# A change to a kernel

A Trainium2 kernel in raw Bass. Each change is traced through the code before it is run; then its result is given, and at the end why.

## The inputs

The reference program's inputs, by name, type and shape:

~~~text
x: float32 [1, 128, 256]
ctx_1024: float32 [1, 12544, 256]
mask_BxSxS2_bf0: bool [1, 128, 12544]
L0_xattn_Wq: float32 [256, 256]
L0_xattn_bq: float32 [256]
L0_xattn_Wk: float32 [256, 256]
L0_xattn_bk: float32 [256]
L0_xattn_Wv: float32 [256, 256]
L0_xattn_bv: float32 [256]
L0_attn_Wqvk: float32 [256, 768]
L0_attn_Wo: float32 [256, 256]
L0_ffn_w_gate: float32 [768, 256]
L0_ffn_w_up: float32 [768, 256]
L0_ffn_w_down: float32 [256, 768]
~~~

## The kernel

This version passes the check below. Parts that the changes do not touch are left out, as marked.

~~~python
import concourse.bass as bass
from concourse import mybir
from contextlib import ExitStack
H = 16
HD = 16
D = H * HD
Q = 128
SK = 12544
F = 768
P = 128
DC = D // P
KT = SK // P
T = 7
NB = KT // T
BK = T * P
HK = BK // 2
HT = H // DC
PR = H // 2
SLOTS = 3
STRIDE = SLOTS + 1
SR = 96
VW = HD + 1
TILE_ROWS = P // 4
PAIR_ROWS = P // 2
MAX_ROWS = (32, 96)
NG = H // 2
PIECES = 4
UP = (6, 8)
# ... lines 29 to 34 stand in the diff
               ("k", 1, 0), None, ("v", 2), None, ("k", 1, 1), None, ("v", 3), None)
ROOT_GUESS = 1597463007.0
LEAST = -3.0e38
# ... lines 38 to 44 left out
LAG = NG // 2
# ... lines 46 to 51 left out
WARM = (14, 10, 7, 8, 9, 13, 6, 2)
def perceiver_layer(nc: bass.Bass, x_d, ctx_d, maskn_d, maskt_d, wqn_d, wqr_d, bqn_d, bqr_d, wk_d, bk_d, wv_d, bv_d,
                    wqvk_d, wo_d, wgate_d, wup_d, wdown_d, eye_d, headmask_d, pairmask_d, causal_d, out_d):
# ... lines 55 to 62 stand in the diff
        def sb(name, shape, dt=f32):
            return enter(nc.sbuf_tensor(name, shape, dt))
        def sem(name):
            return enter(nc.semaphore(name))
        early = sb("early", [P, 2 * DC * BK + 3 * BK + 2 * T * H * VW])
        ctx_t = early[:, 0:DC * BK]
        staged = early[:, DC * BK:DC * BK + BK].bitcast(bf16).rearrange("p (b h k) -> p b h k", b=2, h=2)
        running_at, o2 = DC * BK + BK, DC * BK + BK + H * HK // 2
        running = early[:, running_at:o2].bitcast(bf16).rearrange("p (h k) -> p h k", h=H)
        v_new = early[:, o2:o2 + 2 * T * H * VW].rearrange("p (b t h w) -> p b t h w", b=2, t=T, h=H)
# ... lines 73 to 83 stand in the diff
        probs = [area[:, n * UP[0] * 2 * Q:(UP[0] + n * UP[1]) * 2 * Q] for area in (middle, late) for n in range(2)]
# ... lines 85 to 91 stand in the diff
        w_hi = sb("w_hi", [P, 2, DC, D], f32r)
        w_lo = sb("w_lo", [P, 2, DC, D], f32r)
        wqvk = sb("wqvk", [P, DC, 3 * D])
# ... lines 95 to 97 left out
        bk = sb("bk", [P, DC])
        bv = sb("bv", [P, D])
        eye = sb("eye", [P, P])
# ... lines 101 to 109 left out
        mask_b = sb("mask_b", [P, 2, BK], bf16)
# ... lines 111 to 115 left out
        xt = sb("xt", [P, DC, Q])
        block_max = sb("block_max", [P, H, 4])
        row_max, run_max = block_max[:, :, 2], block_max[:, :, 3]
        peak = sb("peak", [P, 2])
        stats = sb("stats", [P, 24])
# ... lines 121 to 126 stand in the diff
        w_scale = sb("w_scale", [P, WN // BLOCK])
        w_rec = sb("w_rec", [P, WN // BLOCK])
        ps_a = enter(nc.psum_tensor("ps_a", [P, 7, 512], f32))
        ps_k = enter(nc.psum_tensor("ps_k", [P, 512], f32))
        ps_v = ps_a[:, 6, :]
        UNIT_BANK = (0, UP[0] // 2)
        attended = ps_k[:, :]
        ps_x = ps_a[:, 4, :]
        flipped_banks = (ps_a[:, 4, :], ps_a[:, 5, :], ps_v, ps_k[:, :])
# ... lines 136 to 138 left out
        bk_in, bv_in, causal_in, attn_w_in, ffn_w_in = (
            sem(n) for n in ("bk_in", "bv_in", "causal_in", "attn_w_in", "ffn_w_in"))
        mask_all_in = [sem(f"mask_all_in{i}") for i in range(2)]
        first_in = [sem(f"first_in{i}") for i in range(2)]
        ctx_in = [sem(f"ctx_in{i}") for i in range(2)]
        mask_in = [sem(f"mask_in{i}") for i in range(2)]
        mask_t_in = [sem(f"mask_t_in{i}") for i in range(2)]
# ... lines 146 to 152 stand in the diff
            sem(n) for n in ("consts_set", "row_mask_clear", "rows_ready", "x3_ready", "bias_ready", "eye_spread"))
        ctx_hi_ready, ctx_split, w_split = sem("ctx_hi_ready"), sem("ctx_split"), sem("w_split")
        shared_scored = sem("shared_scored")
# ... lines 156 to 161 stand in the diff
        scored, exp_done, prob_slots_free = (sem(n) for n in ("scored", "exp_done", "prob_slots_free"))
        q_ready, q_projected, q_copied, q_spread = sem("q_ready"), sem("q_projected"), sem("q_copied"), sem("q_spread")
        normed, transposed, transposed_copied = sem("normed"), sem("transposed"), sem("transposed_copied")
# ... lines 165 to 178 left out
        rows_rounded, gate_scale_ready, gate_shifted = sem("rows_rounded"), sem("gate_scale_ready"), sem("gate_shifted")
        last_scale_ready, part_shifted, part_ready, down_done, result_ready = (
            sem(n) for n in ("last_scale_ready", "part_shifted", "part_ready", "down_done", "result_ready"))
# ... lines 182 to 187 stand in the diff
        down_wt = down_w[:, :].rearrange("p (t o) -> p t o", t=FT)
        q2_split = late[:, 0:2 * D].rearrange("p (e m q) -> p e m q", e=2, m=DC)
        k2_t = late[:, H * Q:H * Q + DC * Q].rearrange("p (m k) -> p m k", m=DC)
        v2_sb = late[:, 2304:2304 + H * VW].rearrange("p (h w) -> p h w", h=H)
# ... lines 192 to 194 left out
        qr = v_in[:, 0:PR * Q].rearrange("p (a q) -> p a q", a=PR)
        qh = v_in[:, PR * Q:2 * PR * Q].rearrange("p (a q) -> p a q", a=PR)
# ... lines 197 to 199 left out
        def first_piece(tile, n):
            c, half = n % 2, slice(n // 2 * HK, (n // 2 + 1) * HK)
            return tile[:, c, half]
        def group_heads(u):
            m, e, n = u // 4, u // 2 % 2, u % 2
            rows = ((2, 3), (0, 1)) if n == 0 else ((0, 1), (2, 3))
# ... lines 206 to 217 left out
        def max_rows(ab, part):
            row, a = MAX_ROWS[ab], part * PR // 2
# ... lines 220 to 226 left out
        def _(sp):
            sp.dma_start(x0[:], x_d).then_inc(x_in, 16)
            sp.dma_start(eye[:], eye_d).then_inc(eye_in, 16)
            sp.dma_start(w_kv[:, 0:DC * D], wk_d.rearrange("p c n -> p (c n)")).then_inc(wk_in, 16)
            for n in range(2):
                half = slice(n * HK, (n + 1) * HK)
                sp.dma_start(ctx_t.rearrange("p (c k) -> p c k", c=DC)[:, :, half], ctx_d[0][:, :, half]).then_inc(first_in[n], 16)
            sp.dma_start(w_kv[:, DC * D:], wv_d.rearrange("p c n -> p (c n)")).then_inc(wv_in, 16)
            sp.dma_start(wqn[:], wqn_d).then_inc(wqn_in, 16)
            sp.dma_start(bk[:], bk_d).then_inc(bk_in, 16)
            sp.dma_start(bqn[:], bqn_d).then_inc(bq_in, 16)
            sp.dma_start(head_mask[:], headmask_d).then_inc(masks_in, 16)
            for n in range(2):
                blocks = slice(n * NB // 2, (n + 1) * NB // 2)
                sp.dma_start(mask_all.rearrange("p (b k) -> p b k", b=NB)[:, blocks, :],
                             maskn_d[blocks].rearrange("b p k -> p b k")).then_inc(mask_all_in[n], 16)
            sp.dma_start(causal[:], causal_d).then_inc(causal_in, 16)
            sp.wait_ge(row_mask_clear, 1)
            for slot in range(1, STRIDE):
                sp.dma_start(row_mask[slot::STRIDE, 0:2], pairmask_d[0:2 * HD, :]).then_inc(rows_in, 16)
            sp.dma_start(row_mask[SLOTS::STRIDE, 2:4], pairmask_d[0:2 * HD, :]).then_inc(rows_in, 16)
            sp.dma_start(ctx_bufs[1], ctx_d[1]).then_inc(ctx_in[1], 16)
            sp.dma_start(bv[:], bv_d).then_inc(bv_in, 16)
            sp.dma_start(wqvk[:], wqvk_d).then_inc(attn_w_in, 16)
            sp.dma_start(wo[:], wo_d).then_inc(attn_w_in, 16)
            def load(s, par):
                sp.wait_ge(ctx_split, (s - 1) * PIECES)
# ... lines 254 to 286 stand in the diff
                store_values(NB - 2 + par, par)
# ... lines 288 to 325 stand in the diff
            def split_context(s, par, first):
                for n in range(PIECES):
                    pool.wait_ge(ctx_hi_ready, s * PIECES + n + 1)
                    if not first:
                        pool.wait_ge(run_taken, (s - 2) * NG + LAG + 2 * n)
                    c, half = n // 2, slice(n % 2 * HK, (n % 2 + 1) * HK)
                    nc.gpsimd.tensor_tensor(ctx_lo[:, par, c, half], ctx_bufs[par][:, c * BK:(c + 1) * BK][:, half],
                                            ctx_hi[:, par, c, half].bitcast(f32), ALU.subtract).then_inc(ctx_split, 1)
            def load_rows(s, par, first):
                if not first:
                    pool.wait_ge(mask_in[par], (s - par) * 8)
                    pool.wait_ge(max_scored, (s - 1) * NG)
                pool.dma_start(mask_b[:, par, :], maskn_d[s].bitcast(u8)).then_inc(mask_in[par], 16)
            def spread_queries(ab):
                nc.gpsimd.tensor_scalar(q_stack[:, :, ab, :], qr, row_mask[:, ab:ab + 1], 1.0, ALU.mult,
                                        ALU.mult).then_inc(q_spread, 1)
                nc.gpsimd.tensor_scalar(qh, qr, row_mask[:, 2 + ab:3 + ab], 1.0, ALU.mult, ALU.mult).then_inc(q_spread, 1)
                pool.wait_ge(q_spread, 4 * ab + 1)
                nc.gpsimd.tensor_scalar(q_stack[:, :, ab, :], q_stack[:, :, ab, :].bitcast(f32), row_mask[:, 4:5], 1.0,
                                        ALU.mult, ALU.mult).then_inc(q_spread, 1)
                pool.wait_ge(q_spread, 4 * ab + 3)
                nc.gpsimd.tensor_tensor(q_stack[:, :, ab, :], q_stack[:, :, ab, :].bitcast(f32), qh,
                                        ALU.add).then_inc(q_spread, 1)
                pool.wait_ge(q_spread, 4 * ab + 4)
# ... lines 350 to 352 left out
            pool.wait_ge(ctx_split, PIECES)
# ... lines 354 to 360 left out
            for n, (fill, value) in enumerate(fills[-2:]):
                nc.gpsimd.memset(fill, value).then_inc(consts_set, 1)
                pool.wait_ge(consts_set, len(fills) - 1 + n)
            split_context(3, 1, False)
            load_rows(3, 1, False)
            with pool.Fori(2, NB // 2) as i:
                split_context(i * 2, 0, False)
                load_rows(i * 2, 0, False)
                split_context(i * 2 + 1, 1, False)
# ... lines 370 to 377 stand in the diff
            with pool.Fori(1, NB // 2) as i:
                for par in range(2):
                    b = i * 2 + par
                    pool.wait_ge(mask_t_in[par], i * 16)
                    pool.wait_ge(scored, (b - 1) * UNITS)
                    pool.dma_start(mask_b[:, par, :], maskt_d[b].bitcast(u8)).then_inc(mask_t_in[par], 16)
        @block.scalar
        def _(act):
            def high_piece(s, par, n):
                c, half = n // 2, slice(n % 2 * HK, (n % 2 + 1) * HK)
                act.wait_ge(ctx_in[par], s * 8 + par * 8)
                nc.scalar.copy(ctx_hi[:, par, c, half], ctx_bufs[par][:, c * BK:(c + 1) * BK][:, half]).then_inc(ctx_hi_ready, 1)
# ... lines 390 to 392 left out
            def high_weights(part, arrived):
                act.wait_ge(arrived, 16)
                nc.scalar.copy(w_hi[:, part].rearrange("p c n -> p (c n)"),
                               w_kv[:, part * DC * D:(part + 1) * DC * D]).then_inc(w_high, 1)
            act.wait_ge(consts_set, 6)
            nc.scalar.activation(stats[:, 20:21], magic[:, 0:1], ACT.Sqrt)
            act.wait_ge(eye_in, 16)
            nc.scalar.copy(eye_4.rearrange("p (n s) -> p n s", s=STRIDE),
                           eye[:, :].unsqueeze(2).to_broadcast([P, P, STRIDE])).then_inc(eye_spread, 1)
# ... lines 402 to 404 left out
            for n in range(PIECES):
                act.wait_ge(first_in[n // 2], 16)
                nc.scalar.copy(first_piece(ctx_hi[:, 0], n), first_piece(ctx_bufs[0].rearrange("p (c k) -> p c k", c=DC), n)
                               ).then_inc(ctx_hi_ready, 1)
            high_weights(1, wv_in)
            act.wait_ge(bk_in, 16)
            def evacuate_keys(s, par, m, n, first):
# ... lines 412 to 418 stand in the diff
                tiles = V_TILES[k]
                nc.scalar.copy(v_new[:, par, tiles[0]:tiles[-1] + 1, :, 0:HD],
                               ps_v[:, 0:len(tiles) * D].rearrange("p (t h d) -> p t h d", t=len(tiles), h=H)
                               ).then_inc(v_evacuated, 1)
            def copy_scores(s, u):
                act.wait_ge(max_scored, s * NG + u + 1)
                if isinstance(s, int) and s == 0:
                    nc.scalar.copy(copied_rows(u), pair_scores(u, 0)).then_inc(run_taken, 1)
                else:
                    act.wait_ge(run_taken, s * NG + u - 1)
                    nc.scalar.copy(staged[:, u % 2], pair_scores(u, 0)).then_inc(max_copied, 1)
            def evacuate(s, par, first=False, ahead=2):
                if not (isinstance(s, int) and s < 2):
                    act.wait_ge(max_scored, (s - 1) * NG)
                    act.wait_ge(v_stored[par], (s - par) * 8)
                for slot, work in enumerate(PROJECTIONS):
# ... lines 435 to 439 left out
                    if work[0] == "v":
                        evacuate_values(s, par, work[1])
                        if first and work[1] == 0:
                            nc.scalar.mul(big_eye[:], eye[:], BIG).then_inc(eyes_set, 1)
                            nc.scalar.copy(eye_b[:], eye[:]).then_inc(eyes_set, 1)
# ... lines 445 to 452 left out
                    else:
                        evacuate_keys(s, par, work[1], work[2], isinstance(s, int) and s < 2)
                        if first and slot == 0:
                            act.wait_ge(bq_in, 16)
                            nc.scalar.mul(bqs[:], bqn[:], HD ** -0.5).then_inc(bias_ready, 1)
                            act.wait_ge(bias_ready, 1)
                            act.wait_ge(q_projected, 1)
                            for m in range(DC):
                                nc.scalar.activation(x3[:, m * Q:(m + 1) * Q], ps_a[:, 1, m * Q:(m + 1) * Q], ACT.Identity,
                                                     bias=bqs[:, m:m + 1], scale=HD ** -0.5).then_inc(x3_ready, 1)
# ... lines 463 to 485 left out
            for par in range(2):
                act.wait_ge(v_stored[par], 16 * NB // 2)
            with act.Fori(0, NB // 2) as i:
                for u in range(2 * UNITS):
                    n = i * 2 * UNITS + u
                    act.wait_ge(scored, n + 1)
                    act.wait_ge(prob_slots_free, n + 1)
                    width = len(GROUPS[u % UNITS]) * 2 * Q
                    nc.scalar.activation(probs[u % SLOTS_P][:, 0:width],
                                         ps_a[:, UNIT_BANK[u % 2]:UNIT_BANK[u % 2] + UP[u % 2] // 2, :].rearrange("p a n -> p (a n)"),
                                         ACT.Exp).then_inc(exp_done, 1)
# ... lines 497 to 502 left out
            nc.scalar.copy(v2_sb[:, :, 0:HD], ps_a[:, 5, 0:D].rearrange("p (h d) -> p h d", h=H)).then_inc(v2_copied, 1)
# ... lines 504 to 511 left out
            nc.scalar.copy(xt[:, :, :].rearrange("p c q -> p (c q)"), ps_k[:, 0:D]).then_inc(transposed_copied, 1)
# ... lines 513 to 523 left out
            nc.scalar.activation(up_q, up_q, ACT.Identity, bias=magic[:, 1:2]).then_inc(up_unshifted, 1)
# ... lines 525 to 536 left out
        def _(dve):
            steps = [0]
            def link(instruction):
                steps[0] += 1
                instruction.then_inc(dve_steps, 1)
                dve.wait_ge(dve_steps, steps[0])
# ... lines 543 to 559 left out
            def low_piece(n):
                dve.wait_ge(ctx_hi_ready, n + 1)
                nc.vector.tensor_tensor(first_piece(ctx_lo[:, 0], n), first_piece(ctx_bufs[0].rearrange("p (c k) -> p c k", c=DC), n),
                                        first_piece(ctx_hi[:, 0], n).bitcast(f32), ALU.subtract).then_inc(ctx_split, 1)
            def low_weights(part):
                dve.wait_ge(w_high, part + 1)
                nc.vector.tensor_tensor(w_lo[:, part].rearrange("p c n -> p (c n)"), w_kv[:, part * DC * D:(part + 1) * DC * D],
                                        w_hi[:, part].rearrange("p c n -> p (c n)").bitcast(f32),
                                        ALU.subtract).then_inc(w_split, 1)
# ... lines 569 to 572 left out
            dve.wait_ge(bk_in, 16)
            def low_keys(s, par, m, n):
                half = slice(n * HK, (n + 1) * HK)
# ... lines 576 to 583 stand in the diff
            low_piece(3)
            dve.wait_ge(masks_in, 16)
            link(nc.vector.tensor_reduce(parity_mask[:], head_mask[:, :].rearrange("p (j e) -> p e j", e=2), AX.X, ALU.max))
            dve.wait_ge(x3_ready, DC)
            nc.vector.tensor_tensor(q_pair[:, :, :, :].rearrange("p e m q -> p e (m q)"),
                                    x3[:, :].unsqueeze(1).to_broadcast([P, 2, D]),
                                    parity_mask[:, :].unsqueeze(2).to_broadcast([P, 2, D]), ALU.mult).then_inc(q_ready, 1)
# ... lines 591 to 598 left out
            dve.wait_ge(rows_in, 16 * STRIDE)
            link(nc.vector.tensor_tensor(row_mask[:, 4:6], row_mask[:, 0:4:2], row_mask[:, 1:4:2], ALU.add))
            link(nc.vector.tensor_scalar(row_mask[:, 5:6], row_mask[:, 5:6], -2.0, None, ALU.mult))
            nc.vector.tensor_tensor(row_mask[:, 4:5], row_mask[:, 4:5], row_mask[:, 5:6], ALU.add).then_inc(rows_ready, 1)
            dve.wait_ge(flag_summed, 1)
            nc.vector.tensor_scalar(flag_i[0:1, 0:1], ps_a[0:1, 3, 0:1], 0.0, None, ALU.is_gt).then_inc(flag_ready, 1)
            def maximum(s, par, u):
                known = isinstance(s, int)
                dve.wait_ge(max_scored, s * NG + u + 1)
                nc.vector.tensor_reduce(block_max[:, 2 * u:2 * u + 2, par], pair_scores(u, 1), AX.X, ALU.max).then_inc(max_taken, 1)
                if not (known and s == 0):
                    if u % LAG == 0:
                        dve.wait_ge(run_taken, (s - 1) * NG + LAG + u)
                    dve.wait_ge(max_copied, (s - 1) * NG + u + 1)
                    nc.vector.tensor_tensor(copied_rows(u), copied_rows(u), staged[:, u % 2], ALU.max).then_inc(run_taken, 1)
            def fold_block_maxima(s, par):
                dve.wait_ge(max_taken, s * NG + NG)
                dve.wait_ge(row_max_ready, s + 1)
                nc.vector.tensor_tensor(row_max, row_max, block_max[:, :, par], ALU.max).then_inc(row_max_ready, 1)
# ... lines 618 to 624 stand in the diff
                    if u == NG - 1:
                        fold_block_maxima(s - 1, 1 - par)
            step(0, 0, range(H - 2 * LAG, H, 2))
            step(1, 1)
            with dve.Fori(1, NB // 2) as i:
                step(i * 2, 0)
                step(i * 2 + 1, 1)
            for u in range(LAG, NG):
                maximum(NB - 1, 1, u)
            dve.wait_ge(run_taken, NB * NG)
            dve.wait_ge(max_taken, NB * NG)
            dve.wait_ge(row_max_ready, NB)
            width = HK // 2
            while width >= HK // 16:
                link(nc.vector.tensor_tensor(running[:, :, 0:width], running[:, :, 0:width], running[:, :, width:2 * width],
                                             ALU.max))
                width //= 2
            link(nc.vector.tensor_reduce(run_max, running[:, :, 0:2 * width], AX.X, ALU.max))
            nc.vector.tensor_reduce(neg_max[:], block_max[:, :, :], AX.X, ALU.max,
                                    negate=True).then_inc(row_max_ready, 1)
            dve.wait_ge(q_spread, 8)
# ... lines 646 to 655 stand in the diff
            link(nc.vector.tensor_scalar(w_raw, w_raw, MAGIC, MAGIC, ALU.add, ALU.subtract))
            link(nc.vector.tensor_scalar(w_raw, w_raw, 7.0, -8.0, ALU.min, ALU.max))
            link(nc.vector.tensor_tensor(w_blocks, w_blocks, scale_b, ALU.mult))
            link(nc.vector.transpose(down_w[:], w_raw[:, 2 * DC * F:]))
            link(nc.vector.transpose(w_raw[:, 2 * DC * F:], w_raw[:, DC * F:2 * DC * F]))
            nc.vector.transpose(w_raw[:, DC * F:2 * DC * F], w_raw[:, 0:DC * F]).then_inc(weights_ready, 1)
            dve.wait_ge(bv_in, 16)
            link(nc.vector.tensor_tensor(x1[:], x0[:], bv[:], ALU.add))
            dve.wait_ge(prob_slots_free, NB * UNITS + SLOTS_P)
            for half in range(2):
# ... lines 666 to 677 left out
            nc.vector.tensor_tensor(q2_split.rearrange("p e m q -> p e (m q)"),
                                    ps_a[:, 4, 0:D].unsqueeze(1).to_broadcast([P, 2, D]),
                                    parity_mask[:, :].unsqueeze(2).to_broadcast([P, 2, D]), ALU.mult).then_inc(q2_copied, 1)
            for j in range(4):
                dve.wait_ge(self_scored, 1)
                nc.vector.tensor_reduce(self_max[:, 4 * j:4 * j + 4], ps_a[:, j, :].rearrange("p (n k) -> p n k", n=4),
                                        AX.X, ALU.max, negate=True).then_inc(self_max_ready, 1)
            for half in range(2):
                dve.wait_ge(self_attended, half + 1)
# ... lines 687 to 698 left out
            nc.vector.tensor_copy(xt[:, :, :].rearrange("p c q -> p (c q)"), ps_k[:, 0:D]).then_inc(wv_copied, 1)
# ... lines 700 to 723 left out
            nc.vector.tensor_scalar(turned_rows, turned_rows, MAGIC, small[:, 8:9], ALU.subtract, ALU.mult).then_inc(rows_rounded, 1)
# ... lines 725 to 734 left out
            nc.vector.tensor_scalar(gate_q, gate_q, MAGIC, small[:, 8:9], ALU.subtract, ALU.mult).then_inc(gate_ready, 1)
# ... lines 736 to 742 left out
            nc.vector.tensor_tensor_reduce(hidden, sig, gate_size, 1.0, 0.0, ALU.mult, ALU.max, peak[:, 0:1]).then_inc(peak_ready, 1)
# ... lines 744 to 746 left out
            nc.vector.tensor_scalar(small[:, 14:15], small[:, 8:9], small[:, 12:13], None, ALU.mult).then_inc(both_scales_ready, 1)
# ... lines 748 to 750 left out
            nc.vector.tensor_tensor_reduce(hidden, hidden, up_q, 1.0, 0.0, ALU.mult, ALU.max, peak[:, 0:1]).then_inc(peak_ready, 1)
            dve.wait_ge(signs_taken, 2)
            nc.vector.tensor_tensor(gate_sign, gate_sign, up_sign, ALU.mult).then_inc(signs_ready, 1)
            scales(5, 1, 8).then_inc(last_scale_ready, 1)
            dve.wait_ge(last_scale_ready, 1)
            for n, part in enumerate(TILE_PARTS):
                at = slice(part.start * Q, part.stop * Q)
# ... lines 758 to 764 left out
                link(nc.vector.tensor_scalar(columns, columns, MAGIC + 32767.0, MAGIC, ALU.min, ALU.subtract))
                nc.vector.tensor_tensor(columns, columns, gate_sign[:, at], ALU.mult).then_inc(part_ready, 1)
            dve.wait_ge(down_done, 1)
            nc.vector.scalar_tensor_tensor(x3[:], ps_k[:, 0:D], small[:, 8:9], x2[:], ALU.mult, ALU.add).then_inc(result_ready, 1)
        @block.tensor
        def _(pe):
            part_pairs = ((w_hi, ctx_hi), (w_hi, ctx_lo), (w_lo, ctx_hi))
            terms = [(w, part, c) for w, part in part_pairs for c in range(DC)]
# ... lines 773 to 779 stand in the diff
                    last = nc.tensor.matmul(ps_k[:, 0:HK], w[:, 0, c, m * P:(m + 1) * P],
                                            part[:, par, c, n * HK:(n + 1) * HK], start=(k == 0), stop=(k == len(terms) - 1))
                last.then_inc(k_projected, 1)
            def project_values(s, par, k):
                if not (isinstance(s, int) and s == 0 and k == 0):
# ... lines 785 to 790 left out
            def project(s, par, slot):
                work = PROJECTIONS[slot]
# ... lines 793 to 798 left out
            def score_for_max(s, par, u, masked):
                m, n = u // 4, u % 2
                if u % LAG == 0:
                    pe.wait_ge(hi_ready, (s * DC + m + 1) * 2)
# ... lines 803 to 806 left out
                opening = isinstance(s, int) and s * NG + u - 1 < NG
                if opening and s * NG + u > 0:
                    pe.wait_ge(run_taken, s * NG + u)
                if not opening:
                    pe.wait_ge(max_copied, (s - 1) * NG + u)
                if not (opening and s * NG + u < 2):
                    pe.wait_ge(max_taken, s * NG + u - 1)
                keys = slice(n * HK, (n + 1) * HK)
                outs = []
                for w, part in enumerate(group_heads(u)):
# ... lines 817 to 823 stand in the diff
                        last = nc.tensor.matmul(out, big_eye[:], mask_b[:, par, keys], start=False, stop=True,
                                                skip_group_check=True)
                last.then_inc(max_scored, 1)
            def keep_clock(bank, count):
                for _ in range(count):
                    nc.tensor.matmul(bank, zeros_b[:, 0:P], zeros_b[:], start=True, stop=True)
            pe.wait_ge(consts_set, 1)
# ... lines 831 to 848 left out
            pe.wait_ge(ctx_split, PIECES)
# ... lines 850 to 865 left out
            def attend(masked):
                pe.wait_ge(q_ready, 1)
                pe.wait_ge(eyes_set, 2)
                def slots(s, par, which):
                    for slot in which:
                        project(s, par, slot)
                        of_last, u = scored_in(slot)
                        score_for_max(s - of_last, (1 - par) if of_last else par, u, masked)
                def step(s, par):
                    pe.wait_ge(ctx_split, (s + 1) * PIECES)
                    slots(s, par, range(0, H, 2))
# ... lines 877 to 888 stand in the diff
                columns = [head for u in range(NG) for _, head in group_heads(u)[1]]
                for h in range(H):
                    last = nc.tensor.matmul(ps_a[MAX_ROWS[h % 2]:MAX_ROWS[h % 2] + 1, 3 + h // 4, (h % 4) * Q:(h % 4 + 1) * Q], neg_max[:, columns.index(h):columns.index(h) + 1], eye_b[:],
                                            start=True, stop=True)
                    if h % 4 == 3:
                        last.then_inc(max_rows_ready, 1)
                nc.tensor.matmul(attended, zeros_b[:, 0:P], zeros_b[:], start=True, stop=True,
# ... lines 896 to 908 stand in the diff
                        if opening and t == 0 and a % (PR // 2) == 0:
                            pe.wait_ge(first_rows_set, a // (PR // 2) + 1)
                            pe.wait_ge(second_rows_set, a // (PR // 2) + 1)
                        for ab in range(2):
                            bank, at = cell(u, k, ab)
                            if UP[u % 2] == 6 and (k, ab) == (4, 1):
# ... lines 915 to 966 stand in the diff
                    last = nc.tensor.transpose(ps_x[:, c * P:(c + 1) * P], sums_sb[:, c * P:(c + 1) * P], eye[:])
                last.then_inc(sums_turned, 1)
                def turn_rows(nth):
                    pe.wait_ge(normed, nth)
                    for c in range(DC):
                        last = nc.tensor.transpose(ps_k[:, c * Q:(c + 1) * Q], xn[:, c * P:(c + 1) * P], eye[:])
                    last.then_inc(transposed, 1)
                for j in range(4):
                    nc.tensor.matmul(ps_a[:, j, :], big_eye[:], causal_b[:, :].unsqueeze(1).to_broadcast([P, 4, Q]),
# ... lines 976 to 993 left out
                def self_scores(banks, flipped):
                    for m in range(DC):
                        for e in range(2):
                            for j in range(4):
                                rows = slice(j * TILE_ROWS, (j + 1) * TILE_ROWS)
                                q, keys = q2_split[rows, e, m, :], k2_t[rows, m, :]
# ... lines 1000 to 1014 left out
                def lower(j):
                    pe.wait_ge(self_max_ready, j + 1)
                    for n in range(4):
                        at = 4 * j + n
# ... lines 1019 to 1087 left out
def kernel(x, ctx_1024, mask_BxSxS2_bf0, L0_xattn_Wq, L0_xattn_bq, L0_xattn_Wk, L0_xattn_bk, L0_xattn_Wv, L0_xattn_bv,
# ... lines 1089 to 1102 left out
    rows = np.arange(P)
# ... lines 1104 to 1128 left out
    for name, a in arrays.items():
        a = np.ascontiguousarray(a)
        inputs[f"in_{name}"] = a
        args.append(nc.dram_tensor(f"in_{name}", a.shape, mybir.dt.from_np(a.dtype), kind="ExternalInput").ap())
# ... lines 1133 to 1136 left out
~~~

## The check

Each version is built for the chip and then run in the instruction-level simulator with its race detector on. The run must end, and the outputs must be finite and agree with the reference within bounds. A version can fail by a data race, a semaphore race, a deadlock, NaN or inf, wrong values, a read of memory that it has not written, or a refusal by the build. The simulator fills memory that was never written with NaN and refuses most reads of bytes that still belong to an earlier tile.

## Change 1, to the kernel above

~~~diff
--- before.py
+++ after.py
@@ -29,6 +29,8 @@
 GROUPS = [range(g + w * UP[0], g + UP[0] + w * UP[1]) for g in range(0, T * PR, sum(UP)) for w in range(2)]
 UNITS = len(GROUPS)
 SLOTS_P = 4
+BUFS = 3
+WHOLE = 2
 V_TILES = [range(t, min(t + 2, T)) for t in range(0, T, 2)]
 NV = len(V_TILES)
 PROJECTIONS = (("k", 0, 0), None, ("v", 0), None, ("k", 0, 1), None, ("v", 1), None,
@@ -55,8 +57,8 @@
     f32, f32r, bf16 = mybir.dt.float32, mybir.dt.float32r, mybir.dt.bfloat16
     i32, u8 = mybir.dt.int32, mybir.dt.uint8
     ALU, ACT, AX = mybir.AluOpType, mybir.ActivationFunctionType, mybir.AxisListType
-    k_hi_d = nc.dram_tensor("k_hi_scratch", [NB, DC, P, BK], f32, kind="Internal").ap()
-    k_lo_d = nc.dram_tensor("k_lo_scratch", [NB, DC, P, BK], f32, kind="Internal").ap()
+    k_d = nc.dram_tensor("k_scratch", [NB, DC, P, BK], f32, kind="Internal").ap()
+    k_lo_d = nc.dram_tensor("k_lo_scratch", [WHOLE, DC, P, BK], f32, kind="Internal").ap()
     v_d = nc.dram_tensor("v_scratch", [NB, P, T * H * VW], f32, kind="Internal").ap()
     with ExitStack() as stack_of_contexts:
         enter = stack_of_contexts.enter_context
@@ -73,11 +75,14 @@
         WN = 3 * DC * F
         w_raw = early[:, 0:WN]
         late = early[:, WN:WN + 4096]
-        ctx_bufs = (ctx_t, sb("ctx_b", [P, DC * BK])[:, :])
-        k_hi = sb("k_hi", [P, 2, DC, BK], f32r)
-        k_lo = sb("k_lo", [P, DC, BK], f32r)
-        k_stack = sb("k_stack", [P, 2, PR, BK], f32r)
-        ctx_parts = k_stack[:, 1, :, :].rearrange("p (b c l) k -> p b c l k", b=2, c=2)
+        with nc.sbuf_tensor("third", [P, PR * BK], f32) as third_area:
+            third = third_area[:, :]
+        stacks = sb("stacks", [P, BUFS, PR, BK], f32r)
+        k_full = third[:, 0:2 * DC * BK].rearrange("p (b m k) -> p b m k", b=2, m=DC)
+        k_upper = third[:, 0:2 * DC * BK].bitcast(bf16).rearrange("p (b m k h) -> p b m k h", b=2, m=DC, h=2)[:, :, :, :, 1]
+        ctx_bufs = (ctx_t, third[:, 2 * DC * BK:3 * DC * BK])
+        k_lo = third[:, 3 * DC * BK:].rearrange("p (m k) -> p m k", m=DC)
+        ctx_parts = stacks[:, 2, :, :].rearrange("p (b c l) k -> p b c l k", b=2, c=2)
         ctx_hi, ctx_lo = ctx_parts[:, :, 0], ctx_parts[:, :, 1]
         middle = sb("middle", [P, 4 * 8 * Q])
         mask_all = middle[:, 0:SK // 4].bitcast(i32)
@@ -85,7 +90,7 @@
         v_in = sb("v_in", [P, 2 * T * H * VW])
         v_ring = v_in[:, :].rearrange("p (b t h w) -> p b t h w", b=2, t=T, h=H)
         w_kv = v_in[:, 2 * PR * Q:2 * PR * Q + 2 * DC * D]
-        q_pair = sb("q_pair", [P, 2, DC, Q], f32r)
+        q_pair = sb("q_pair", [P, 2, DC, Q], bf16)
         q_stack = sb("q_stack", [P, PR, 2, Q], f32r)
         down_w = sb("down_w", [P, FT * D])
         wqn = sb("wqn", [P, DC, D])
@@ -121,6 +126,8 @@
         small = sb("small", [P, 16])
         parity_mask = sb("parity_mask", [P, 2])
         magic = sb("magic", [P, 3])
+        slot_is = sb("slot_is", [P, STRIDE])
+        hi_sign = sb("hi_sign", [P, 1])
         self_max = sb("self_max", [P, H], bf16)
         flag_f = sb("flag_f", [P, 2])
         flag_i = sb("flag_i", [1, 1], i32)
@@ -146,7 +153,7 @@
         hi_stored = [[sem(f"hi_stored{i}{m}") for m in range(DC)] for i in range(2)]
         lo_stored = [sem(f"lo_stored{m}") for m in range(DC)]
         v_stored = [sem(f"v_stored{i}") for i in range(2)]
-        stack_in = [sem(f"stack_in{i}") for i in range(2)]
+        stack_in = [[sem(f"stack_in{i}{m}") for m in range(DC)] for i in range(BUFS)]
         v_back = [sem(f"v_back{i}") for i in range(2)]
         out_stored = sem("out_stored")
         consts_set, row_mask_clear, rows_ready, x3_ready, bias_ready, eye_spread = (
@@ -156,6 +163,7 @@
         max_copied, run_taken = sem("max_copied"), sem("run_taken")
         k_projected, v_projected, v_evacuated = (sem(n) for n in ("k_projected", "v_projected", "v_evacuated"))
         hi_ready, lo_ready = sem("hi_ready"), sem("lo_ready")
+        rounded, stack_split = sem("rounded"), sem("stack_split")
         max_scored, max_taken = sem("max_scored"), sem("max_taken")
         row_max_ready, max_rows_ready = sem("row_max_ready"), sem("max_rows_ready")
         first_rows_set, second_rows_set = sem("first_rows_set"), sem("second_rows_set")
@@ -182,6 +190,8 @@
         gate_size_ready, signs_taken, signs_ready = sem("gate_size_ready"), sem("signs_taken"), sem("signs_ready")
         dve_steps = sem("dve_steps")
         s_probs_t = middle[:, H * Q:2 * H * Q].rearrange("p (j n q) -> p j n q", j=4, n=4)
+        signed = [w[:, :, :, :].rearrange("p a c n -> p (a c n)")[:, 0:BK] for w in (w_hi, w_lo)]
+        signed.append(early[:, WN + 4096:WN + 4096 + BK].bitcast(f32r))
         w_blocks = w_raw.rearrange("p (n b) -> p n b", b=BLOCK)
         ffn_wt = w_raw[:, DC * F:].rearrange("p (w c o) -> p w c o", w=2, c=DC)
         eye_4 = down_w[:, 0:STRIDE * P]
@@ -254,33 +264,38 @@
                 sp.dma_start(ctx_bufs[par], ctx_d[s]).then_inc(ctx_in[par], 16)
             def store_keys(s, par, m):
                 sp.wait_ge(hi_ready, (s * DC + m + 1) * 2)
-                sp.dma_start(k_hi_d[s, m], k_hi[:, par, m, :].bitcast(f32)).then_inc(hi_stored[par][m], 16)
-                sp.wait_ge(lo_ready, (s * DC + m + 1) * 2)
-                sp.dma_start(k_lo_d[s, m], k_lo[:, m, :].bitcast(f32)).then_inc(lo_stored[m], 16)
+                sp.dma_start(k_d[s, m], k_full[:, par, m, :]).then_inc(hi_stored[par][m], 16)
+                if isinstance(s, int) and s < WHOLE:
+                    sp.wait_ge(lo_ready, (s * DC + m + 1) * 2)
+                    sp.dma_start(k_lo_d[s, m], k_lo[:, m, :]).then_inc(lo_stored[m], 16)
             def store_values(s, par):
                 sp.wait_ge(v_evacuated, s * NV + NV)
                 sp.dma_start(v_d[s], v_new[:, par].rearrange("p t h w -> p (t h w)")).then_inc(v_stored[par], 16)
-            with sp.Fori(1, NB // 2) as i:
+            def move(s, par):
+                load(s + 2, par)
+                store_keys(s, par, 0)
+                store_keys(s, par, 1)
+                store_values(s, par)
+            for s in range(WHOLE):
+                move(s, s)
+            with sp.Fori(WHOLE // 2, NB // 2 - 1) as i:
                 for par in range(2):
-                    s = i * 2 - 2 + par
-                    load(s + 2, par)
-                    store_keys(s, par, 0)
-                    store_keys(s, par, 1)
-                    store_values(s, par)
-            def load_keys(b, par):
+                    move(i * 2 + par, par)
+            def load_keys(b):
                 for m in range(DC):
                     for slot in range(1, STRIDE):
-                        src = (k_lo_d if slot == 2 else k_hi_d)[b, m]
-                        sp.dma_start(k_stack[slot::STRIDE, par, m * PR // 2:(m + 1) * PR // 2, :].bitcast(f32),
-                                     src.rearrange("(p r) k -> r p k", r=2 * HD)).then_inc(stack_in[par], 16)
-            def load_values(b, par):
-                sp.dma_start(v_in[:, par * T * H * VW:(par + 1) * T * H * VW], v_d[b]).then_inc(v_back[par], 16)
+                        src = (k_lo_d if slot == 2 and b < WHOLE else k_d)[b, m]
+                        sp.dma_start(stacks[slot::STRIDE, (b + 1) % BUFS, m * PR // 2:(m + 1) * PR // 2, :].bitcast(f32),
+                                     src.rearrange("(p r) k -> r p k", r=2 * HD)).then_inc(stack_in[b % BUFS][m], 16)
+            def load_values(b):
+                sp.dma_start(v_in[:, b % 2 * T * H * VW:(b % 2 + 1) * T * H * VW], v_d[b]).then_inc(v_back[b % 2], 16)
             def wait_keys_stored(b):
                 for m in range(DC):
                     sp.wait_ge(hi_stored[b][m], 16)
                     sp.wait_ge(lo_stored[m], 16 * (b + 1))
             wait_keys_stored(0)
-            load_keys(0, 0)
+            sp.wait_ge(consts_set, 8)
+            load_keys(0)
             for par in range(2):
                 for m in range(DC):
                     store_keys(NB - 2 + par, par, m)
@@ -288,38 +303,32 @@
             sp.wait_ge(w_split, 2)
             sp.wait_ge(q_spread, 8)
             sp.wait_ge(v_stored[0], 16)
-            load_values(0, 0)
+            load_values(0)
             wait_keys_stored(1)
             sp.wait_ge(consts_set, 9)
-            load_keys(1, 1)
+            load_keys(1)
             sp.wait_ge(v_stored[1], 16)
-            load_values(1, 1)
-            for m in range(DC):
-                for par in range(2):
-                    sp.wait_ge(hi_stored[par][m], 16 * NB // 2)
-                sp.wait_ge(lo_stored[m], 16 * NB)
-            for par in range(2):
-                sp.wait_ge(v_stored[par], 16 * NB // 2)
-            sp.wait_ge(lo_ready, NB * DC * 2)
+            load_values(1)
+            sp.wait_ge(consts_set, 10)
+            load_keys(2)
             sp.wait_ge(row_max_ready, NB + 1)
             sp.dma_start(w_raw[:, 0:DC * F], wup_d).then_inc(ffn_w_in, 16)
             sp.dma_start(w_raw[:, DC * F:2 * DC * F], wgate_d).then_inc(ffn_w_in, 16)
             sp.dma_start(w_raw[:, 2 * DC * F:], wdown_d).then_inc(ffn_w_in, 16)
-            with sp.Fori(1, NB // 2) as i:
-                for par in range(2):
-                    b = i * 2 + par
+            for b in range(2, NB):
+                if b + 1 < NB:
                     sp.wait_ge(scored, (b - 1) * UNITS)
-                    load_keys(b, par)
-                    sp.wait_ge(prob_slots_free, (b - 1) * UNITS + SLOTS_P)
-                    load_values(b, par)
+                    load_keys(b + 1)
+                sp.wait_ge(prob_slots_free, (b - 1) * UNITS + SLOTS_P)
+                load_values(b)
             sp.wait_ge(out_stored, 16)
         @block.gpsimd
         def _(pool):
             fills = ((zeros_b[:], 0.0),
                      (v_new.rearrange("p b t h w -> p (b t h) w")[:, :, HD:VW], 1.0),
                      (ones_c[:], 1.0), (magic[:, 0:1], MAGIC), (magic[:, 1:2], -MAGIC), (magic[:, 2:3], EPS),
-                     (k_stack[:, 0, 0:PR // 2, :].bitcast(f32), 1.0),
-                     (k_stack[:, 0, PR // 2:, :].bitcast(f32), 1.0))
+                     (stacks[:, 1, 0:PR // 2, :].bitcast(f32), 1.0),
+                     (stacks[:, 1, PR // 2:, :].bitcast(f32), 1.0))
             for n, (fill, value) in enumerate(fills[:-2]):
                 nc.gpsimd.memset(fill, value).then_inc(consts_set, 1)
                 pool.wait_ge(consts_set, n + 1)
@@ -370,8 +379,14 @@
                 load_rows(i * 2 + 1, 1, False)
             pool.wait_ge(v_projected, NB * NV)
             pool.wait_ge(ctx_split, NB * PIECES)
-            nc.gpsimd.memset(k_stack[:, 1, :, :].bitcast(f32), 1.0).then_inc(consts_set, 1)
+            nc.gpsimd.memset(stacks[:, 2, :, :].bitcast(f32), 1.0).then_inc(consts_set, 1)
             pool.wait_ge(max_scored, NB * NG)
+            for par in range(2):
+                for m in range(DC):
+                    pool.wait_ge(hi_stored[par][m], 16 * NB // 2)
+            for m in range(DC):
+                pool.wait_ge(lo_stored[m], 16 * WHOLE)
+            nc.gpsimd.memset(stacks[:, 0, :, :].bitcast(f32), 1.0).then_inc(consts_set, 1)
             for b in range(2):
                 pool.wait_ge(mask_in[b], NB * 8)
                 pool.dma_start(mask_b[:, b, :], maskt_d[b].bitcast(u8)).then_inc(mask_t_in[b], 16)
@@ -412,7 +427,8 @@
                 act.wait_ge(k_projected, (s * DC + m) * 2 + n + 1)
                 if not first and n == 0:
                     act.wait_ge(hi_stored[par][m], (s - par) * 8)
-                nc.scalar.activation(k_hi[:, par, m, n * HK:(n + 1) * HK], ps_k[:, 0:HK], ACT.Identity,
+                keys = k_full[:, par, m, n * HK:(n + 1) * HK]
+                nc.scalar.activation(keys.bitcast(f32r) if first else keys, ps_k[:, 0:HK], ACT.Identity,
                                      bias=bk[:, m:m + 1]).then_inc(hi_ready, 1)
             def evacuate_values(s, par, k):
                 act.wait_ge(v_projected, s * NV + k + 1)
@@ -576,8 +592,8 @@
                 dve.wait_ge(hi_ready, (s * DC + m) * 2 + n + 1)
                 if n == 0 and not (isinstance(s, int) and s == 0):
                     dve.wait_ge(lo_stored[m], s * 16)
-                nc.vector.scalar_tensor_tensor(k_lo[:, m, half], ps_k[:, 0:HK], bk[:, m:m + 1],
-                                               k_hi[:, par, m, half].bitcast(f32), ALU.add,
+                nc.vector.scalar_tensor_tensor(k_lo[:, m, half].bitcast(f32r), ps_k[:, 0:HK], bk[:, m:m + 1],
+                                               k_full[:, par, m, half], ALU.add,
                                                ALU.subtract).then_inc(lo_ready, 1)
             low_keys(0, 0, 0, 0)
             low_piece(2)
@@ -618,7 +634,7 @@
             def step(s, par, slots=range(0, H, 2)):
                 for slot in slots:
                     work = PROJECTIONS[slot]
-                    if work[0] == "k":
+                    if work[0] == "k" and isinstance(s, int) and s < WHOLE:
                         low_keys(s, par, work[1], work[2])
                     of_last, u = scored_in(slot)
                     maximum(s - of_last, (1 - par) if of_last else par, u)
@@ -646,10 +662,39 @@
             for part in range(2):
                 dve.wait_ge(max_rows_ready, 2 * part + 2)
                 nc.vector.tensor_scalar(*max_rows(1, part), 1.0, None, ALU.mult).then_inc(second_rows_set, 1)
-            dve.wait_ge(ffn_w_in, 48)
+            link(nc.vector.tensor_reduce(slot_is[:], eye[:, :].rearrange("p (r s) -> p s r", s=STRIDE), AX.X, ALU.add))
+            link(nc.vector.tensor_scalar(hi_sign[:], slot_is[:, 2:3], -2.0, 1.0, ALU.mult, ALU.add))
+            link(nc.vector.tensor_tensor(hi_sign[:], hi_sign[:], slot_is[:, 0:1], ALU.subtract))
+            for par in range(2):
+                dve.wait_ge(v_stored[par], 16 * NB // 2)
+            def arrived(b, m):
+                dve.wait_ge(stack_in[b % BUFS][m], b // BUFS * 48 + 48)
+            def round_row(b, a):
+                if a % (PR // 2) == 0:
+                    arrived(b, a // (PR // 2))
+                if (b - WHOLE) * PR + a >= len(signed):
+                    dve.wait_ge(stack_split, (b - WHOLE + 1) * PR + a - len(signed) + 1)
+                nc.vector.tensor_scalar(signed[((b - WHOLE) * PR + a) % len(signed)], stacks[:, (b + 1) % BUFS, a, :].bitcast(f32), hi_sign[:], slot_is[:, 0:1],
+                                        ALU.mult, ALU.add).then_inc(rounded, 1)
+            def split_stack(b):
+                round_row(b, 0)
+                for a in range(PR):
+                    if a + 1 < PR:
+                        round_row(b, a + 1)
+                    dve.wait_ge(rounded, (b - WHOLE) * PR + a + 1)
+                    row = stacks[:, (b + 1) % BUFS, a, :]
+                    nc.vector.scalar_tensor_tensor(row, row.bitcast(f32), slot_is[:, 2:3], signed[((b - WHOLE) * PR + a) % len(signed)].bitcast(f32), ALU.mult,
+                                                   ALU.add).then_inc(stack_split, 1)
             scale_b = w_scale[:, :].unsqueeze(2).to_broadcast([P, WN // BLOCK, BLOCK])
             rec_b = w_rec[:, :].unsqueeze(2).to_broadcast([P, WN // BLOCK, BLOCK])
+            for m in range(DC):
+                arrived(1, m)
+            nc.vector.memset(peak[:], 0.0).then_inc(stack_split, PR)
+            split_stack(2)
+            dve.wait_ge(ffn_w_in, 48)
             link(nc.vector.tensor_reduce(w_scale[:], w_blocks, AX.X, ALU.max, apply_absolute_value=True))
+            for b in range(3, NB):
+                split_stack(b)
             link(nc.vector.tensor_scalar(w_scale[:], w_scale[:], 1.0 / 7.0, 1e-12, ALU.mult, ALU.max))
             link(nc.vector.reciprocal(w_rec[:], w_scale[:]))
             link(nc.vector.tensor_tensor(w_blocks, w_blocks, rec_b, ALU.mult))
@@ -773,7 +818,8 @@
             def project_keys(s, par, m, n):
                 very_first = isinstance(s, int) and s == 0 and m == 0 and n == 0
                 if not very_first:
-                    pe.wait_ge(lo_ready, (s * DC + m) * 2 + n)
+                    whole = isinstance(s, int) and s < WHOLE
+                    pe.wait_ge(lo_ready if whole else hi_ready, (s * DC + m) * 2 + n)
                 for k, (w, part, c) in enumerate(terms):
                     if very_first:
                         pe.wait_ge((ctx_hi_ready, ctx_split, w_split)[k // DC], c + 1 if k < 2 * DC else 1)
@@ -817,7 +863,7 @@
                     for at, (j, head) in enumerate(part):
                         rows = slice(j * TILE_ROWS, (j + 1) * TILE_ROWS)
                         outs.append(pair_scores(u, w)[:, at, :])
-                        last = nc.tensor.matmul(outs[-1], q_pair[rows, head % 2, m, :], k_hi[rows, par, m, keys],
+                        last = nc.tensor.matmul(outs[-1], q_pair[rows, head % 2, m, :], k_upper[rows, par, m, keys],
                                                 start=True, stop=not masked, skip_group_check=True)
                 if masked:
                     for out in outs:
@@ -877,12 +923,13 @@
                 score_for_max(0, 0, 0, masked)
                 slots(0, 0, range(H - 2 * LAG + 2, H, 2))
                 step(1, 1)
+                pe.wait_ge(lo_ready, WHOLE * DC * 2)
                 with pe.Fori(1, NB // 2) as i:
                     step(i * 2, 0)
                     step(i * 2 + 1, 1)
                 for u in range(LAG, NG):
                     score_for_max(NB - 1, 1, u, masked)
-                pe.wait_ge(lo_ready, NB * DC * 2)
+                pe.wait_ge(hi_ready, NB * DC * 2)
                 keep_clock(attended, WARM_FOLD)
                 pe.wait_ge(row_max_ready, NB + 1)
                 pe.wait_ge(v_evacuated, NB * NV)
@@ -896,13 +943,13 @@
                                  skip_group_check=True).then_inc(prob_slots_free, SLOTS_P)
                 pe.wait_ge(q_spread, 8)
                 pe.wait_ge(consts_set, 8)
-                def score(b_par, u, shared, opening=False):
+                def score(b, u, shared, opening=False):
                     base = UNIT_BANK[u % 2]
                     if masked:
                         places = [(cell(u, k, ab), g // PR) for k, g in enumerate(GROUPS[u]) for ab in range(2)]
                         for (bank, at), t in places:
                             nc.tensor.matmul(ps_a[:, base + bank, at * Q:(at + 1) * Q], big_eye[:],
-                                             mask_b[:, b_par, t * P:(t + 1) * P], start=(at == 0), stop=False,
+                                             mask_b[:, b % 2, t * P:(t + 1) * P], start=(at == 0), stop=False,
                                              skip_group_check=True)
                     for k, g in enumerate(GROUPS[u]):
                         t, a = divmod(g, PR)
@@ -915,52 +962,53 @@
                                 pe.wait_ge(shared_scored, shared)
                             half = slice(ab * PAIR_ROWS, (ab + 1) * PAIR_ROWS)
                             last = nc.tensor.matmul(ps_a[:, base + bank, at * Q:(at + 1) * Q],
-                                                    k_stack[half, b_par, a, t * P:(t + 1) * P], q_stack[half, a, ab, :],
+                                                    stacks[half, (b + 1) % BUFS, a, t * P:(t + 1) * P], q_stack[half, a, ab, :],
                                                     start=not masked, stop=True, skip_group_check=True)
                             if UP[u % 2] == 6 and (k, ab) == (1, 0):
                                 last.then_inc(shared_scored, 1)
                     last.then_inc(scored, 1)
-                def add_up(b_par, u, slot):
+                def add_up(b, u, slot):
                     for k in range(2 * len(GROUPS[u])):
                         t, h = divmod(2 * GROUPS[u][0] + k, H)
                         j, c = h % 4, h // 4
                         bank, at = cell(u, k // 2, k % 2)
                         col = bank * 4 + at
-                        last = nc.tensor.matmul(attended[32 * j:32 * j + VW, c * Q:(c + 1) * Q], v_ring[:, b_par, t, h, :],
+                        last = nc.tensor.matmul(attended[32 * j:32 * j + VW, c * Q:(c + 1) * Q], v_ring[:, b % 2, t, h, :],
                                                 probs[slot][:, col * Q:(col + 1) * Q], start=False, stop=False,
                                                 skip_group_check=True)
                     last.then_inc(prob_slots_free, 1)
-                def arrive(b, par):
-                    pe.wait_ge(stack_in[par], (b - par) * 48 + 96)
+                def arrive(b, j):
+                    pe.wait_ge(stack_split, b * PR)
                     if masked:
-                        pe.wait_ge(mask_t_in[par], (b - par) * 8 + 16)
-                def two_blocks(i, final):
-                    for u in range(0, 2 * UNITS, 2):
-                        ending = final and u == 2 * UNITS - 2
+                        pe.wait_ge(mask_t_in[j % 2], (b - j % 2) * 8 + 16)
+                def blocks(first, count, final):
+                    for u in range(0, count * UNITS, 2):
+                        ending = final and u == count * UNITS - 2
                         for w in (u, u + 1):
                             if not ending:
-                                pe.wait_ge(exp_done, i * (2 * UNITS) + w + 1)
-                                nxt = (w + 2) % (2 * UNITS)
-                                if nxt == 0:
-                                    arrive(i * 2 + 2, 0)
-                                if nxt == UNITS:
-                                    pe.wait_ge(consts_set, 9)
-                                    arrive(i * 2 + 1, 1)
-                                score(nxt // UNITS, nxt % UNITS, i * UNITS + w // 2 + 2)
+                                pe.wait_ge(exp_done, first * UNITS + w + 1)
+                                j, unit = divmod(w + 2, UNITS)
+                                if unit == 0:
+                                    arrive(first + j, j)
+                                score(j, unit, first * (UNITS // 2) + w // 2 + 2)
                         if u % UNITS == 0:
-                            pe.wait_ge(v_back[u // UNITS], i * 16 + 16)
+                            pe.wait_ge(v_back[u // UNITS % 2], (first + u // UNITS - u // UNITS % 2) * 8 + 16)
                         for w in (u, u + 1):
                             if ending:
-                                pe.wait_ge(exp_done, i * (2 * UNITS) + w + 1)
+                                pe.wait_ge(exp_done, first * UNITS + w + 1)
                             add_up(w // UNITS, w % UNITS, w % SLOTS_P)
-                arrive(0, 0)
+                for m in range(DC):
+                    pe.wait_ge(stack_in[0][m], 48)
+                if masked:
+                    pe.wait_ge(mask_t_in[0], 16)
                 score(0, 0, 1, True)
                 score(0, 1, 1, True)
                 for _ in range(WARM_PASS):
                     nc.tensor.matmul(attended, zeros_b[:, 0:P], zeros_b[:], start=False, stop=False, skip_group_check=True)
-                with pe.Fori(0, NB // 2 - 1) as i:
-                    two_blocks(i, False)
-                two_blocks(NB // 2 - 1, True)
+                period = 2 * BUFS
+                with pe.Fori(0, NB // period) as i:
+                    blocks(i * period, period, False)
+                blocks(NB // period * period, NB % period, True)
             def finish():
                 for c in range(4):
                     pe.wait_ge(sums_copied, c // 2 + 1)
~~~

### Trace

**1. Hunks in order.**
- `BUFS = 3`, `WHOLE = 2`.
- DRAM: `k_d` replaces `k_hi_d`; `k_lo_d` shrinks to 2 blocks.
- SBUF: `third` is opened and closed, then `stacks` [P,3,PR,BK] is allocated; `k_full`, `k_upper`, `ctx_bufs[1]`, `k_lo` are views of `third`; `ctx_parts` is `stacks[:, 2]`.
- `q_pair` becomes bf16; new `slot_is`, `hi_sign`.
- `stack_in[3][2]`, `rounded`, `stack_split`.
- `signed`: views of `w_hi`, `w_lo`, `early`.
- SP: `move`, low stores only for s<2, `load_keys(b)` into `stacks[(b+1)%3]`, final store waits removed, unrolled load loop.
- Pool: fills move to `stacks[:, 1]`, `[:, 2]`, new fill of `[:, 0]`.
- ACT and DVE write `k_full`, `k_lo`; low keys only for s<2.
- DVE: `round_row`, `split_stack`.
- PE: `hi_ready` wait, `k_upper` operand, `lo_ready` wait, `arrive`, `blocks`.

**2. Constants.** NB=14, BK=896, PR=8, DC=2, PIECES=4, WN=4608. `GROUPS` has g = 0, 14, 28, 42 with two groups each, so UNITS=8.

**3. Where does `third` lie?** It holds 7168 fp32 per partition, one `stacks` buffer. It is freed before `stacks` is allocated, and the Pool waits for every key store before filling `stacks[:, 0]`, which fits an overlap with buffer 0. `k_full` takes 0:3584, `ctx_bufs[1]` 3584:5376, `k_lo` 5376:7168, exactly the size. All are written and read under the name `third`. Buffer 0 is first read after the whole-buffer memset under the name `stacks`. The old `ctx_b`, `k_hi`, `k_lo` (7168) plus `k_stack` (14336) equal `stacks` (21504), so with the overlap space does not grow; `q_pair` shrinks by 1 KiB.

**4. Is the fill of `stacks[:, 0]` ordered after all users of `third`?** PE reads of `k_upper` end by `max_scored` NB·NG. Stores end by `hi_stored` 112 and `lo_stored` 32. The `ctx_bufs[1]` readers: ACT's copies precede each `ctx_split` increment through `ctx_hi_ready`, and the Pool waits `ctx_split` 56. DVE's reads of `k_full` precede `lo_stored`. The memset is `consts_set` increment 10, and SP waits for 10 before `load_keys(2)` into buffer 0. Increment 9 (buffer 2) comes from the same queue earlier, and `load_keys(1)` waits for 9.

**5. The wait for 9.** `sp.wait_ge(consts_set, 9)` could be met while increment 10 is close behind. The Pool issues the second memset after waits on `max_scored` and the stores, with no wait on `consts_set` 9. Both increments come from the Pool queue, which the Trainium skill, "PSUM — Partial Sum Buffer", calls strict FIFO; an increment fires at completion, when all eight cores are done. Value 9 belongs to the buffer-2 fill.

**6. SP moves.** s=0,1 static, `Fori(1, 6)` gives s=2..11, loading blocks 2..13; blocks 12, 13 are stored afterwards. `hi_stored[par][m]` ends at 7·16=112. `lo_stored[m]` ends at 32. DVE's wait `lo_stored[m]`, 16 at s=1 is reachable. `load_keys(0)` gains `consts_set` 8, the fills of buffer 1.

**7. `ps_k` reuse.** For s<2 PE waits `lo_ready`, which follows `hi_ready`. For s≥2 it waits `hi_ready` at (2s+m)·2+n; before the loop it waits `lo_ready` 8, the final count (2·2·2), so DVE's last read of `ps_k` is covered. ACT's overwrite of `k_full[par]` at s=2 follows `k_projected`, hence `lo_ready` 8, and `hi_stored`.

**8. Removed SP waits: are DRAM loads ordered after their stores?** `load_keys(b≥2)` comes after `consts_set` 10, which follows `hi_stored` 112. `load_values(b≥2)` formerly followed `v_stored` 112 on SP. Now it waits `prob_slots_free` (b−1)·8+4. At b=2 that is 12, eight `add_up`s, which follow `exp_done`, and ACT waits `v_stored[par]` 112 before its first Exp. The chain closes.

**9. Do the FFN weight DMAs race the last value stores?** `w_raw` is `early[0:4608]`: `ctx_t` 0:1792, `staged` 1792:2688, `running` 2688:6272. `v_new` starts at 6272 and runs 3808. `w_raw` misses `v_new`; `row_max_ready` 15 covers `running` and `staged`. Reads of `ctx_t` (block 12) precede `ctx_split`, then PE's step, then `max_scored`, then DVE's increment.

**10. `signed`.** `signed[2]` is `early[8704:9600]`, inside `v_new` (6272:10080), beyond `late` (4608:8704). DVE waits `v_stored` 112 first. `w_hi`, `w_lo` rows have 1024 ≥ 896 elements; their PE readers end at `v_projected` 56, which precedes `v_evacuated` and `v_stored`, and the key projections precede `max_scored`. `probs` in `late` span at most 1536:3584 of it, clear of 8704.

**11. `stack_split` counts.** The memset of `peak` adds 8 after block 1 arrives. Index i=(b−2)·8+a brings the count to 8+i+1. `round_row` with i≥3 waits (b−1)·8+a−2 = 8+(i−3)+1, the reader of the same slot. At b=2, a=3 the wait is 9, issued during a=2, after stt(0) was issued. At b=3, a=0 it is 14 against 16 issued. `rounded` i+1 guards each read. `arrive(b)` waits 8b: b=1 → 8, b=2 → 16, b=13 → 104, the total. `peak` is next used after the attention and is written before any read.

**12. Buffer rotation.** `load_keys(b+1)` writes buffer (b+2)%3, last used by block b−2, after `scored` (b−1)·8, when blocks 0..b−2 are scored. DVE's split of b−2 preceded that scoring through `arrive`. `stack_in[b%3][m]` gains 48 per load; b=3 waits 96, b=13 waits 240 on index 1 (loads 1,4,7,10,13). Each earlier load on the same semaphore was awaited before `scored` released the next.

**13. PE loop.** `Fori(0, 2)` covers blocks 0..11, the tail 12, 13. With period 6, j keeps both parity and residue mod 3; j=6 scores the next first block in buffer 1. `v_back`: first=6, block 1 waits 6·8+16=64, the fourth load on index 1 (1,3,5,7). Shared count at first=6, w=0: 26, as the old i=3 gave 24+2. Deadlock test: DVE waits `ffn_w_in` after `split_stack(2)`; SP issues those DMAs before its loop. `load_keys(3)` needs `scored` 8, block 0 only. No cycle.

**14. Values.** `slot_is[p,s]` is 1 where p%4=s. `hi_sign` is 0, 1, −1, 1 for slots 0..3. Slot 0: signed=1, result 0+1=1, overwriting no max rows, only rows of `stacks` which held 1. Slots 1, 3: rounded k. Slot 2: k − round(k). This reproduces hi, lo, hi. Blocks 0, 1 are rounded at evacuation. `eye` reached DVE's order through PE and ACT long before.

**15. The maximum pass.** `k_upper` is the upper half-word, a truncated bf16, with step 2 on the moving operand; both operands are bf16. The Trainium skill, "SBUF — State Buffer", requires only element alignment, and a 2-byte offset meets it. The approximate maximum only shifts the exponent and cancels in the normalisation. How the build treats fp32 and f32r writers of bytes that later feed f32r matmuls is something the Trainium skill does not say; the fills already use `.bitcast(f32)`.

**16. Weighing.** No certain fault was found. The riskiest access is the fill of `stacks[:, 0]` over `third`, closed by `pool.wait_ge(hi_stored[par][m], 16 * NB // 2)` and `sp.wait_ge(consts_set, 10)`. Remaining risk lies in build checks on dtypes and in omitted lines. The forecast is a pass.

Verdict before the run: it passes the check (chance of passing: 62 in 100).

### Result

The version passed the check.

## Why change 1 passed

A near version read memory that it had not written, or went out of bounds:

~~~text
RuntimeError: Attempt to read data for sbuf tensor stacks (id: 8) accessed memory that's potentially conflicting with
  - raw_stacks (line 78, 
~~~

From that version to this one (the hunks that bear on the fault; 5 others are left out):

~~~diff
--- before.py
+++ after.py
@@ -76,6 +76,6 @@
         w_raw = early[:, 0:WN]
         late = early[:, WN:WN + 4096]
-        with nc.sbuf_tensor("raw_stacks", [P, BUFS, PR, BK], f32) as raw_stacks:
-            third = raw_stacks[:, 2].rearrange("p a k -> p (a k)")
+        with nc.sbuf_tensor("third", [P, PR * BK], f32) as third_area:
+            third = third_area[:, :]
         stacks = sb("stacks", [P, BUFS, PR, BK], f32r)
         k_full = third[:, 0:2 * DC * BK].rearrange("p (b m k) -> p b m k", b=2, m=DC)
@@ -285,5 +286,5 @@
                     for slot in range(1, STRIDE):
                         src = (k_lo_d if slot == 2 and b < WHOLE else k_d)[b, m]
-                        sp.dma_start(raw_stacks[slot::STRIDE, b % BUFS, m * PR // 2:(m + 1) * PR // 2, :],
+                        sp.dma_start(stacks[slot::STRIDE, (b + 1) % BUFS, m * PR // 2:(m + 1) * PR // 2, :].bitcast(f32),
                                      src.rearrange("(p r) k -> r p k", r=2 * HD)).then_inc(stack_in[b % BUFS][m], 16)
             def load_values(b):
@@ -309,11 +310,5 @@
             sp.wait_ge(v_stored[1], 16)
             load_values(1)
-            for m in range(DC):
-                for par in range(2):
-                    sp.wait_ge(hi_stored[par][m], 16 * NB // 2)
-            for par in range(2):
-                sp.wait_ge(v_stored[par], 16 * NB // 2)
-            sp.wait_ge(ctx_split, NB * PIECES)
-            sp.wait_ge(max_scored, NB * NG)
+            sp.wait_ge(consts_set, 10)
             load_keys(2)
             sp.wait_ge(row_max_ready, NB + 1)
@@ -333,6 +328,6 @@
                      (v_new.rearrange("p b t h w -> p (b t h) w")[:, :, HD:VW], 1.0),
                      (ones_c[:], 1.0), (magic[:, 0:1], MAGIC), (magic[:, 1:2], -MAGIC), (magic[:, 2:3], EPS),
-                     (raw_stacks[:, 0, 0:PR // 2, :], 1.0),
-                     (raw_stacks[:, 0, PR // 2:, :], 1.0))
+                     (stacks[:, 1, 0:PR // 2, :].bitcast(f32), 1.0),
+                     (stacks[:, 1, PR // 2:, :].bitcast(f32), 1.0))
             for n, (fill, value) in enumerate(fills[:-2]):
                 nc.gpsimd.memset(fill, value).then_inc(consts_set, 1)
@@ -385,6 +380,12 @@
             pool.wait_ge(v_projected, NB * NV)
             pool.wait_ge(ctx_split, NB * PIECES)
-            nc.gpsimd.memset(raw_stacks[:, 1, :, :], 1.0).then_inc(consts_set, 1)
+            nc.gpsimd.memset(stacks[:, 2, :, :].bitcast(f32), 1.0).then_inc(consts_set, 1)
             pool.wait_ge(max_scored, NB * NG)
+            for par in range(2):
+                for m in range(DC):
+                    pool.wait_ge(hi_stored[par][m], 16 * NB // 2)
+            for m in range(DC):
+                pool.wait_ge(lo_stored[m], 16 * WHOLE)
+            nc.gpsimd.memset(stacks[:, 0, :, :].bitcast(f32), 1.0).then_inc(consts_set, 1)
             for b in range(2):
                 pool.wait_ge(mask_in[b], NB * 8)
@@ -957,5 +963,5 @@
                             half = slice(ab * PAIR_ROWS, (ab + 1) * PAIR_ROWS)
                             last = nc.tensor.matmul(ps_a[:, base + bank, at * Q:(at + 1) * Q],
-                                                    stacks[half, b % BUFS, a, t * P:(t + 1) * P], q_stack[half, a, ab, :],
+                                                    stacks[half, (b + 1) % BUFS, a, t * P:(t + 1) * P], q_stack[half, a, ab, :],
                                                     start=not masked, stop=True, skip_group_check=True)
                             if UP[u % 2] == 6 and (k, ab) == (1, 0):
~~~

The weakest place is the memory that two tensors share. `third` is closed before `stacks` is allocated, so `stacks` likely starts on its bytes; the near version's message shows such an overlap for `raw_stacks`. The deciding rule is the simulator's, stated by the check and the message: most reads are refused where the bytes still belong to another tensor.

In the near version the fills and `load_keys` write `raw_stacks`, while the score matmul reads `stacks[half, b % BUFS, ...]`. Blocks 0 and 1 are below `WHOLE` and are never split, so nothing rewrites their buffers as `stacks`. The message names the two tensors but no instruction; the refused read is likely the first score of block 0.

This version fills, loads and reads all three buffers as `stacks`. `load_keys` writes only partitions `slot::STRIDE` for slots 1 to 3, so the overlaid buffer needs `nc.gpsimd.memset(stacks[:, 0, :, :].bitcast(f32), 1.0)`, which covers all 7168 elements of every partition. That fill follows `max_scored`, `hi_stored` at 112 and `lo_stored` at 32, and `sp.wait_ge(consts_set, 10)` holds `load_keys(2)` behind it.

The two tensors have the same shape and the message reports them as potentially conflicting; if they coincide byte for byte, which is not printed, the refusal is the simulator's bookkeeping. Neither version was run on a chip.

The trace in hindsight. The forecast was right. Steps 3 and 4 decided it: buffer 0 is refilled under the name `stacks` after every user of `third`.

Step 10 is false in "`probs` in `late` span at most 1536:3584": the two views are 0:1536 and 1536:3584, so they span 0:3584, still clear of `signed[2]`.

Step 3 guessed where `third` lies. Step 11's claim on `peak` and step 14's remark on max rows rested on left-out lines.

The result settles the doubts of step 15 for the build and the simulator: fp32 and f32r views of the same bytes and the strided bf16 operand were accepted. Step 5's order of increments 9 and 10 raised no semaphore race.

To carry over. Where a closed SBUF tensor and a later one share bytes, check for each read, including blocks that skip a rewriting pass, that the bytes were last written under the name that reads them. Check too that the write which takes the bytes over covers every partition and waits for all users of the old name.
